# A change to a kernel

A Trainium2 kernel in raw Bass for eight cores. Each change is traced through the code before it is run; then its result is given, and at the end why.

## The inputs

The reference program's inputs, by name, type and shape, before any split over the cores:

~~~text
L0_attn_a_x: float32 [8, 2048, 1024]
L0_attn_a_W_in: float32 [1024, 4096]
L0_attn_a_conv_w: float32 [2048, 1, 4]
L0_attn_a_W_x: float32 [2048, 32]
L0_attn_a_W_dt: float32 [16, 2048]
L0_attn_a_b_dt: float32 [2048]
L0_attn_a_W_Bp: float32 [16, 2048]
L0_attn_a_D_param: float32 [2048]
L0_attn_a_W_out: float32 [2048, 1024]
L0_attn_b_W: float32 [2048, 1024]
L0_ffn_w_gate: int32 [3072, 1024]
L0_ffn_w_up: int32 [3072, 1024]
L0_ffn_w_down: int32 [1024, 3072]
~~~

## The kernel

This version passes the check below. Parts that the changes do not touch are left out, as marked.

~~~python
import math
import numpy as np
import ml_dtypes
import concourse.bass as bass
import concourse.mybir as mybir
from concourse.bass_utils import run_bass_kernel_spmd
F32 = mybir.dt.float32
BF16 = mybir.dt.bfloat16
I32 = mybir.dt.int32
AF = mybir.ActivationFunctionType
ALU = mybir.AluOpType
AX = mybir.AxisListType
P = 128
D = 1024
ND = 8
DI = 2048
NCI = 16
L = 2048
NT = 16
H = 3072
NH = 24
TCM = 512
NKM = L // TCM
NPAIR = NKM * 8
TCF = 512
NKF = L // TCF
EPS = 1e-5
BASE = 16512
TH_MIN = 1.0 - 2.0 * math.exp(-1e-4)
TH_MAX = 1.0 - 2.0 / math.e
def blocks(view, off, step, n, inner):
    return bass.AP(view.tensor, view.offset + off,
                   [list(view.ap[0]), [step, n], [1, inner]])
def build_nc():
    nc = bass.Bass("TRN2", target_bir_lowering=False)
    x_ext = nc.dram_tensor("x", [L, D], F32, kind="ExternalInput")
    w_in = nc.dram_tensor("w_in", [16 * P, 2048], F32, kind="ExternalInput")
    conv_wt = nc.dram_tensor("conv_wt", [P, 64], F32, kind="ExternalInput")
    w_x = nc.dram_tensor("w_x", [P, NCI * 48], F32, kind="ExternalInput")
    w_dt = nc.dram_tensor("w_dt", [17, DI], F32, kind="ExternalInput")
    w_bp = nc.dram_tensor("w_bp", [16, DI], F32, kind="ExternalInput")
    d_par = nc.dram_tensor("d_par", [P, 16], F32, kind="ExternalInput")
    w_out = nc.dram_tensor("w_out", [P, NCI * D], F32, kind="ExternalInput")
    wt_at = nc.dram_tensor("wt_at", [D, 2048], F32, kind="ExternalInput")
    wgu_i = nc.dram_tensor("wgu_i", [H, 2048], I32, kind="ExternalInput")
    wd_i = nc.dram_tensor("wd_i", [H, D], I32, kind="ExternalInput")
    ident_e = nc.dram_tensor("ident", [P, P], BF16, kind="ExternalInput")
    mask_e = nc.dram_tensor("mask", [P, P], F32, kind="ExternalInput")
    out_ext = nc.dram_tensor("out", [L, D], F32, kind="ExternalOutput")
    xs1 = nc.dram_tensor("xs1", [L, D], F32)
    xs2 = nc.dram_tensor("xs2", [L, D], F32)
    xs3 = nc.dram_tensor("xs3", [L, D], F32)
    wgu_c = nc.dram_tensor("wgu_c", [H, 2048], BF16)
    wd_c = nc.dram_tensor("wd_c", [H, D], BF16)
    def sb(name, off, cols, dt, rows=P):
        return nc.alloc_sbuf_tensor_at(name, [rows, cols], dt, offset=off)
    ident = sb("ident_s", BASE, 128, BF16)
    mask = sb("mask_s", BASE + 256, 128, F32)
    convw = sb("convw", BASE + 768, 64, F32)
    dpar = sb("dpar", BASE + 1024, 16, F32)
    carry = sb("carry", BASE + 1088, 16, F32)
    eps = sb("eps", BASE + 1152, 4, F32)
    ehalf = sb("ehalf", BASE + 1184, 4, F32)
    halo = sb("halo", BASE + 1216, 64, BF16)
    whl = sb("whl", BASE + 1344, 128, BF16)
    bns = sb("bns", BASE + 1632, 24, F32)
    fmv = sb("fmv", BASE + 1728, 8, F32)
    fsd = sb("fsd", BASE + 1760, 8, F32)
    frstd = sb("frstd", BASE + 1792, 8, F32)
    fnmr = sb("fnmr", BASE + 1824, 8, F32)
    amv = sb("amv", BASE + 1856, 32, F32)
    asd = sb("asd", BASE + 1984, 16, F32)
    arstd = sb("arstd", BASE + 2048, 16, F32)
    anmr = sb("anmr", BASE + 2112, 16, F32)
    aonepr = sb("aonepr", BASE + 2176, 16, F32)
    m4 = sb("m4", BASE + 2240, 8, F32)
    nmax = sb("nmax", BASE + 2272, 16, F32)
    rsum = sb("rsum", BASE + 2336, 16, F32)
    recip = sb("recip", BASE + 2400, 16, F32)
    F0 = BASE + 2560
    win = sb("win", F0, 32768, BF16)
    wout = sb("wout", F0 + 65536, 16384, BF16)
    xnt = [sb(f"xnt{i}", F0 + 98304 + i * 8192, 4096, BF16) for i in range(2)]
    u = sb("u", F0 + 114688, 8192, BF16)
    yb = sb("yb", F0 + 131072, 8192, BF16)
    th = [sb(f"th{i}", F0 + 147456 + i * 4096, 1024, F32) for i in range(2)]
    ub = [sb(f"ub{i}", F0 + 155648 + i * 4096, 1024, F32) for i in range(2)]
    diag = [sb(f"diag{i}", F0 + 163840 + i * 4096, 2048, BF16) for i in range(2)]
    xcr = [sb(f"xcr{i}", F0 + 172032 + i * 2080, 1040, BF16) for i in range(2)]
    sz = [sb(f"sz{i}", F0 + 176192 + i * 2048, 1024, BF16) for i in range(2)]
    xnb = [sb(f"xnb{i}", F0 + 180288 + i * 2048, 1024, BF16) for i in range(2)]
    wx = sb("wx", F0 + 184384, NCI * 48, BF16)
    xp = sb("xp", F0 + 185920, 512, BF16, rows=48)
    wdb = sb("wdb", F0 + 186944, 2048, BF16, rows=48)
    xt = [sb(f"xt{i}", F0 + 191040 + i * 4096, 1024, F32) for i in range(4)]
    win_stage = [sb(f"win_stage{i}", F0 + o, 2048, F32)
                 for i, o in enumerate((131072, 139264, 147456, 155648))]
    wgu = [sb(f"wgu{i}", F0 + i * 4096, 2048, BF16) for i in range(NH)]
    fxnt = xnt
    wd = [sb(f"wd{i}", F0 + 114688 + i * 2048, 1024, BF16) for i in range(NH)]
    hsb = [sb(f"hsb{i}", F0 + (163840 if i < 8 else 168000) + i * 1024, 512, BF16)
           for i in range(NH)]
    gs = [sb(f"gs{i}", F0 + 172032 + i * 2048, 512, F32) for i in range(2)]
    fxn = [sb(f"fxn{i}", F0 + 192576 + i * 2048, 1024, BF16) for i in range(2)]
    xr = [sb(f"xr{i}", F0 + 196672 + i * 4096, 1024, F32) for i in range(3)]
    wt = [sb(f"wt{i}", F0 + i * 16384, 8192, BF16) for i in range(2)]
    axnt = sb("axnt", F0 + 32768, 16384, BF16)
    kt = sb("kt", F0 + 65536, 16384, BF16)
    vt = sb("vt", F0 + 114688, 16384, BF16)
    probs = [sb(f"probs{i}", F0 + 147456 + i * 4096, 2048, BF16) for i in range(2)]
    probt = [sb(f"probt{i}", F0 + 155648 + i * 4096, 2048, BF16) for i in range(2)]
    ar = [sb("ar0", F0 + 106496, 1024, F32), sb("ar1", F0 + 110592, 1024, F32),
          sb("ar2", F0 + 172032, 1024, F32)]
    axn = [sb(f"axn{i}", F0 + 192576 + i * 2048, 1024, BF16) for i in range(2)]
    cr = [sb(f"cr{i}", F0 + o, 1024, F32)
          for i, o in enumerate((163840, 167936, 176192, 180288, 184384, 188480))] + ar
    ps_s = nc.alloc_psum_tensor("ps_s", [P, 4096], F32)
    psb = [ps_s[:, i * 512:(i + 1) * 512] for i in range(8)]
    tb = [psb[i].bitcast(BF16) for i in range(8)]
    def S(name):
        return nc.alloc_semaphore(name)
    d_const, d_mask, d_wx, d_wdb, d_wout = (S("d_const"), S("d_mask"), S("d_wx"), S("d_wdb"),
                                           S("d_wout"))
    d_win = [S(f"d_win{i}") for i in range(4)]
    d_wz = [S(f"d_wz{i}") for i in range(8)]
    d_x = [S(f"d_x{i}") for i in range(4)]
    d_mst = [S(f"d_mst{i}") for i in range(4)]
    d_wgc, d_wdc = S("d_wgc"), S("d_wdc")
    d_wgu = [S(f"d_wgu{i}") for i in range(8)]
    d_wd = [S(f"d_wd{i}") for i in range(8)]
    d_xr = [S(f"d_xr{i}") for i in range(3)]
    d_fst = [S(f"d_fst{i}") for i in range(3)]
    d_ar = [S(f"d_ar{i}") for i in range(3)]
    d_wt = [S(f"d_wt{i}") for i in range(2)]
    d_cr = [S(f"d_cr{i}") for i in range(9)]
    d_ast = [S(f"d_ast{i}") for i in range(9)]
    m_tr, m_xcmm, m_cv, m_zmm = S("m_tr"), S("m_xcmm"), S("m_cv"), S("m_zmm")
    m_xp, m_db, m_wo = S("m_xp"), S("m_db"), S("m_wo")
    m_sd, m_xcev, m_u, m_sz, m_th, m_a = (S("m_sd"), S("m_xcev"), S("m_u"), S("m_sz"),
                                          S("m_th"), S("m_a"))
    m_init, m_wincast, m_mv, m_xn, m_xnt = (S("m_init"), S("m_wincast"), S("m_mv"), S("m_xn"),
                                            S("m_xnt"))
    m_xpe, m_ub, m_clip, m_scan, m_y, m_res = (S("m_xpe"), S("m_ub"), S("m_clip"), S("m_scan"),
                                               S("m_y"), S("m_res"))
    m_diag, m_g = S("m_diag"), S("m_g")
    f_mv, f_sd, f_xn, f_tr, f_xnt = S("f_mv"), S("f_sd"), S("f_xn"), S("f_tr"), S("f_xnt")
    f_umm, f_silu, f_h = S("f_umm"), S("f_silu"), S("f_h")
    f_dn, f_res = S("f_dn"), S("f_res")
    a_mv, a_sd, a_st, a_xn, a_tr, a_xnt = (S("a_mv"), S("a_sd"), S("a_st"), S("a_xn"),
                                           S("a_tr"), S("a_xnt"))
    a_kmm, a_vmm, a_kev, a_vev = S("a_kmm"), S("a_vmm"), S("a_kev"), S("a_vev")
    a_sc, a_nmax, a_exp, a_xpn = S("a_sc"), S("a_nmax"), S("a_exp"), S("a_xpn")
    a_ptr, a_ptev, a_av, a_x3 = S("a_ptr"), S("a_ptev"), S("a_av"), S("a_x3")
    ptg = [sum((q + 8) // 8 for q in range(qi)) for qi in range(NT + 1)]
    def normed_in(f, c):
        return c in ((2, 3), (1, 2, 3))[f]
    LN2 = 8
    def ln_of(f, c, tt):
        return (LN2 + c * 4 if f else (c - 2) * 4) + tt
    ring = []
    for f in range(2):
        for c in range(NKF):
            if normed_in(f, c + 1):
                ring += [(f, "ln", c + 1, tt) for tt in range(4)]
            ring += [(f, "res", c, tt) for tt in range(4)]
    ring_at = {key: r for r, key in enumerate(ring)}
    stores = {}
    n_st = [0, 0, 0]
    for r, key in enumerate(ring):
        if key[1] == "res":
            n_st[r % 3] += 1
            stores[key] = n_st[r % 3]
    def tile_of(f, c, tt):
        return (f * NKF + c) * 4 + tt
    def stored(f, c):
        out = {}
        for cc in range(c + 1):
            for tt in range(4):
                r = ring_at[(f, "res", cc, tt)]
                out[r % 3] = stores[(f, "res", cc, tt)]
        return sorted(out.items())
    X_LN = (1, 2, 3, 5, 7, 9)
    X_RES = (4, 6, 8, 10)
    def sp_program(e):
        def load_gate_up(f, hi):
            n = f * NH + hi
            if n >= 8:
                e.wait_ge(d_wgu[n % 8], 16 * (n // 8))
            e.dma_start(wgu[hi][:], wgu_c[hi * P:(hi + 1) * P, :]).then_inc(d_wgu[n % 8], 16)
        def load_down(f, hi):
            n = f * NH + hi
            if n >= 8:
                e.wait_ge(d_wd[n % 8], 16 * (n // 8))
            e.dma_start(wd[hi][:], wd_c[hi * P:(hi + 1) * P, :]).then_inc(d_wd[n % 8], 16)
        def load_x(f, kind, c, tt):
            r = ring_at[(f, kind, c, tt)]
            if r >= 3:
                pf, pkind, pc, ptt = ring[r - 3]
                if pkind == "ln":
                    e.wait_ge(f_xn, ln_of(pf, pc, ptt) + 1)
                else:
                    e.wait_ge(d_fst[r % 3], 16 * stores[ring[r - 3]])
            t = c * 4 + tt
            src = xs1 if f == 0 else xs3
            e.dma_start(xr[r % 3][:], src[t * P:(t + 1) * P, :]).then_inc(d_xr[r % 3], 16)
        def load_chunk(f, c):
            if normed_in(f, c + 1):
                for tt in range(4):
                    load_x(f, "ln", c + 1, tt)
            for tt in range(4):
                load_x(f, "res", c, tt)
        def load_a(t):
            if t >= 3:
                e.wait_ge(a_xn, t - 2)
            e.dma_start(ar[t % 3][:], xs2[t * P:(t + 1) * P, :]).then_inc(d_ar[t % 3], 16)
        def load_core(q):
            if q >= 9:
                e.wait_ge(d_ast[q % 9], 16 * (q // 9))
            if q in (9, 10, 11, 12):
                e.wait_ge(f_xn, LN2 + q - 9 + 1)
            e.dma_start(cr[q % 9][:], xs2[q * P:(q + 1) * P, :]).then_inc(d_cr[q % 9], 16)
        for tt in range(2, 4):
            e.dma_start(xt[tt][:], x_ext[tt * P:(tt + 1) * P, :]).then_inc(d_x[tt], 16)
        e.dma_start(dpar[:], d_par[:]).then_inc(d_const, 16)
        for g in range(8):
            if g >= 4:
                e.wait_ge(m_wincast, g - 3)
            e.dma_start(win_stage[g % 4][:], w_in[g * P:(g + 1) * P, :]).then_inc(d_win[g % 4], 16)
        e.dma_start(mask[:], mask_e[:]).then_inc(d_mask, 16)
        for k in range(NKM):
            for tt in range(4):
                if k == 0:
                    e.wait_ge(m_xn, 4 + tt + 1)
                else:
                    e.wait_ge(d_mst[tt], 16 * k)
                t = 4 * ((k + 2) % 4) + tt
                src = x_ext if k < 2 else xs1
                e.dma_start(xt[tt][:], src[t * P:(t + 1) * P, :]).then_inc(d_x[tt], 16)
            for tt in range(4):
                e.wait_ge(m_xn, 4 * (k + 2) + tt + 1)
                t = 4 * k + tt
                e.dma_start(xt[tt][:], x_ext[t * P:(t + 1) * P, :]).then_inc(d_x[tt], 16)
            if k == 2:
                e.wait_ge(m_xcmm, NPAIR)
                e.wait_ge(d_wgc, 16 * NH)
                for hi in range(8):
                    load_gate_up(0, hi)
            elif k == 3:
                e.wait_ge(m_zmm, NPAIR)
                for hi in range(8, 16):
                    load_gate_up(0, hi)
            for tt in range(4):
                t = 4 * k + tt
                e.wait_ge(m_res, t + 1)
                e.dma_start(xs1[t * P:(t + 1) * P, :], xt[tt][:]).then_inc(d_mst[tt], 16)
        e.wait_ge(m_wo, NT)
        e.wait_ge(m_res, NT)
        e.wait_ge(m_g, NPAIR)
        for hi in range(16, NH):
            load_gate_up(0, hi)
        e.wait_ge(d_wdc, 16 * NH)
        for hi in range(NH):
            load_down(0, hi)
        for tt in range(4):
            e.wait_ge(d_mst[tt], 16 * NKM)
        for c in range(NKF - 1):
            load_chunk(0, c)
        for tt in range(3):
            load_x(0, "res", 3, tt)
        e.wait_ge(f_h, 4 * NH)
        for slot, n in stored(0, 2):
            e.wait_ge(d_fst[slot], 16 * n)
        for t in range(3):
            load_a(t)
        load_x(0, "res", 3, 3)
        for t in range(3, 12):
            load_a(t)
        for slot, n in stored(0, 3):
            e.wait_ge(d_fst[slot], 16 * n)
        for t in range(12, NT):
            load_a(t)
        for q in range(6):
            load_core(q)
        e.wait_ge(a_xn, NT)
        for q in range(6, 9):
            load_core(q)
        e.wait_ge(a_kmm, 32)
        e.wait_ge(a_vmm, 32)
        for hi in range(8):
            load_gate_up(1, hi)
        for q in range(9, NT):
            load_core(q)
        e.wait_ge(a_sc, NT)
        for hi in range(8, NH):
            load_gate_up(1, hi)
        e.wait_ge(a_av, NT)
        for hi in range(NH):
            load_down(1, hi)
        for s in range(9):
            e.wait_ge(d_ast[s], 16 * (2 if s < 7 else 1))
        for c in range(NKF):
            load_chunk(1, c)
        for slot, n in stored(1, 3):
            e.wait_ge(d_fst[slot], 16 * n)
    def pe_program(e):
        def m_transpose(j, tt):
            n = 4 * j + tt
            e.wait_ge(m_xn, n + 1)
            if n == 0:
                e.wait_ge(d_const, 16 * 3)
            if n >= 2:
                e.wait_ge(m_xnt, n - 1)
            if j >= 2:
                e.wait_ge(m_sz, 8 * (j - 1))
            for dj in range(ND):
                i = e.transpose(tb[4 + tt % 2][:, dj * P:(dj + 1) * P],
                                xnb[tt % 2][:, dj * P:(dj + 1) * P], ident[:])
            i.then_inc(m_tr, 1)
        def in_proj(k, slab, bank):
            for half in range(2):
                for dj in range(ND):
                    col = slab * 2048 + dj * 256 + half * P
                    i = e.matmul(psb[bank + half], win[:, col:col + P],
                                 xnt[k % 2][:, dj * TCM:(dj + 1) * TCM],
                                 start=(dj == 0), stop=(dj == ND - 1))
            return i
        def xc_pair(n):
            k, p = divmod(n, 8)
            if p == 0:
                e.wait_ge(m_xnt, 4 * k + 4)
                if k >= 2:
                    e.wait_ge(m_res, 4 * (k - 2) + 3)
            if k == 0:
                e.wait_ge(m_wincast, p + 1)
            if n >= 1:
                e.wait_ge(m_xcev, n)
            in_proj(k, p, 0).then_inc(m_xcmm, 1)
        def z_pair(n):
            k, p = divmod(n, 8)
            if k == 0:
                e.wait_ge(d_wz[p], 16)
            if n >= 1:
                e.wait_ge(m_sz, n)
            else:
                e.wait_ge(m_xnt, 8)
            in_proj(k, 8 + p, 4).then_inc(m_zmm, 1)
        def conv(n):
            k, p = divmod(n, 8)
            e.wait_ge(m_diag, n + 1)
            e.wait_ge(m_xcev, n + 1)
            if n >= 1:
                e.wait_ge(m_u, n)
            if p == 0 and k >= 2:
                e.wait_ge(m_res, 4 * (k - 2) + 4)
            for half in range(2):
                for hl in range(2):
                    for j in range(4):
                        col = ((half * 2 + hl) * 4 + j) * P
                        i = e.matmul(psb[2 + half], diag[n % 2][:, col:col + P],
                                     xcr[n % 2][:, half * 520 + 1 + j:half * 520 + 1 + j + TCM],
                                     start=(hl == 0 and j == 0), stop=(hl == 1 and j == 3))
            i.then_inc(m_cv, 1)
        def x_proj(k):
            e.wait_ge(m_u, 8 * k + 8)
            if k == 0:
                e.wait_ge(d_wx, 16)
            else:
                e.wait_ge(m_th, 16 * k)
            for ci in range(NCI):
                i = e.matmul(psb[6][0:48, :], wx[:, ci * 48:(ci + 1) * 48],
                             u[:, ci * TCM:(ci + 1) * TCM],
                             start=(ci == 0), stop=(ci == NCI - 1))
            i.then_inc(m_xp, 1)
        def dt_b(n, half):
            k, p = divmod(n, 8)
            ci = 2 * p + half
            if ci == 0:
                e.wait_ge(m_xpe, k + 1)
                if k == 0:
                    e.wait_ge(d_wdb, 32)
            if 2 * n + half:
                e.wait_ge(m_th, 2 * n + half)
                e.wait_ge(m_ub, 2 * n + half)
            e.matmul(psb[6], wdb[0:17, ci * P:(ci + 1) * P], xp[0:17, :], start=True, stop=True)
            e.matmul(psb[7], wdb[32:48, ci * P:(ci + 1) * P], xp[32:48, :],
                     start=True, stop=True).then_inc(m_db, 1)
        def out_proj(k, tt, c0, c1):
            t = 4 * k + tt
            if c0 == 0:
                if t == 0:
                    e.wait_ge(d_wout, 16 * 4)
                if tt < 2 and k == NKM - 1:
                    e.wait_ge(f_h, 7 + tt)
                elif tt == 0:
                    e.wait_ge(m_xcev, 8 * k + 16)
                elif tt == 1:
                    e.wait_ge(m_u, 8 * k + 16)
                if tt >= 2:
                    e.wait_ge(m_res, t - 1)
                elif t >= 4:
                    e.wait_ge(m_res, t - 2)
            for ci in range(c0, c1):
                if tt == 0 and ci % 2 == 0:
                    e.wait_ge(m_g, 8 * k + ci // 2 + 1)
                for half in range(2):
                    i = e.matmul(psb[2 * (tt % 2) + half],
                                 yb[:, ci * TCM + tt * P:ci * TCM + (tt + 1) * P],
                                 wout[:, ci * D + half * 512:ci * D + (half + 1) * 512],
                                 start=(ci == 0), stop=(ci == NCI - 1))
            if c1 == NCI:
                i.then_inc(m_wo, 1)
        def gate_up(f, c, hi):
            q = (f * NKF + c) * NH + hi
            if c == 0:
                n = f * NH + hi
                e.wait_ge(d_wgu[n % 8], 16 * (n // 8 + 1))
            if f == 0 and c == 0:
                if hi == 0:
                    e.wait_ge(m_xnt, 20)
                if hi in (0, 1):
                    e.wait_ge(m_res, 11 + hi)
                elif hi in (8, 9):
                    e.wait_ge(m_res, 15 + hi - 8)
            if q >= 2:
                e.wait_ge(f_h, q - 1)
            for gu in range(2):
                for dj in range(ND):
                    col = gu * 1024 + dj * P
                    i = e.matmul(psb[2 * (hi % 2) + gu], wgu[hi][:, col:col + P],
                                 fxnt[c % 2][:, dj * 512:(dj + 1) * 512],
                                 start=(dj == 0), stop=(dj == ND - 1))
            i.then_inc(f_umm, 1)
        for tt in range(4):
            m_transpose(0, tt)
        for p in range(8):
            xc_pair(p)
            if p >= 1:
                conv(p - 1)
            if p == 6:
                m_transpose(1, 0)
                m_transpose(1, 1)
        m_transpose(1, 2)
        m_transpose(1, 3)
        conv(7)
        z_pair(0)
        x_proj(0)
        for k in range(NKM):
            for p in range(8):
                n = 8 * k + p
                dt_b(n, 0)
                if n == 0:
                    xc_pair(8)
                else:
                    z_pair(n)
                dt_b(n, 1)
                if k + 1 < NKM:
                    if n:
                        xc_pair(n + 8)
                    if p >= 1:
                        conv(n + 7)
                else:
                    gate_up(0, 0, p)
            if k + 1 < NKM:
                conv(8 * k + 15)
            m_transpose(k + 2, 0)
            m_transpose(k + 2, 1)
            out_proj(k, 0, 0, 14)
# ... lines 468 to 474 left out
        def f_transpose(f, c, gi):
            for tt in (2 * gi, 2 * gi + 1):
                n = ln_of(f, c, tt)
                e.wait_ge(f_xn, n + 1)
                for dj in range(ND):
                    i = e.transpose(tb[4 + tt][:, dj * P:(dj + 1) * P],
                                    fxn[tt % 2][:, dj * P:(dj + 1) * P], ident[:])
                i.then_inc(f_tr, 1)
        def a_transpose(g):
            for t in (2 * g, 2 * g + 1):
                e.wait_ge(a_xn, t + 1)
                if t >= 2:
                    e.wait_ge(a_xnt, t - 1)
                else:
                    e.wait_ge(f_h, 4 * NH)
                for dj in range(ND):
                    i = e.transpose(tb[t % 2][:, dj * P:(dj + 1) * P],
                                    axn[t % 2][:, dj * P:(dj + 1) * P], ident[:])
                i.then_inc(a_tr, 1)
        def ffn(f):
            for c in range(NKF):
# ... lines 496 to 508 left out
                elif f == 0 and c == 0:
                    e.wait_ge(m_xnt, 24)
                    e.wait_ge(m_th, 2 * NPAIR)
                    e.wait_ge(m_ub, 2 * NPAIR)
                for tt in range(4):
                    t = tile_of(f, c, tt)
# ... lines 515 to 532 left out
        def kv_bank(b):
            if b >= 6:
                cc, j = divmod(b - 6, 16)
                if j < 8:
                    e.wait_ge(a_kev, cc * 8 + j + 1)
                else:
                    e.wait_ge(a_vev, cc * 8 + j - 8 + 1)
            elif b == 2:
                e.wait_ge(f_res, 16)
            return psb[2 + b % 6]
        def keys(c):
            e.wait_ge(a_xnt, 4 * c + 4)
            if c == 0:
                e.wait_ge(d_wt[0], 16 * 8)
            for jc in range(ND):
                bank = kv_bank(16 * c + jc)
                for dj in range(ND):
                    i = e.matmul(bank, wt[0][:, dj * 1024 + jc * P:dj * 1024 + (jc + 1) * P],
                                 axnt[:, dj * 2048 + c * 512:dj * 2048 + (c + 1) * 512],
                                 start=(dj == 0), stop=(dj == ND - 1))
                i.then_inc(a_kmm, 1)
        def values(c):
            if c == 0:
                e.wait_ge(d_wt[1], 16 * 8)
            for j in range(8):
                tt, half = 4 * c + j // 2, j % 2
                bank = kv_bank(16 * c + 8 + j)
                for dj in range(ND):
                    i = e.matmul(bank, axnt[:, dj * 2048 + tt * P:dj * 2048 + (tt + 1) * P],
                                 wt[1][:, dj * 1024 + half * 512:dj * 1024 + (half + 1) * 512],
                                 start=(dj == 0), stop=(dj == ND - 1))
                i.then_inc(a_vmm, 1)
# ... lines 565 to 636 left out
    def act_program(e):
        def m_sqrt(j):
            e.wait_ge(m_mv, 2 * j + 2)
            e.activation(fsd[:, 0:4], blocks(fmv[:], 1, 2, 4, 1), AF.Sqrt, bias=eps[:, 0:1]
                         ).then_inc(m_sd, 2)
        def xc_out(n):
            e.wait_ge(m_xcmm, n + 1)
            if n >= 2:
                e.wait_ge(m_cv, n - 1)
                e.wait_ge(m_diag, n)
            e.copy(blocks(xcr[n % 2][:], 4, 520, 2, TCM), ps_s[:, 0:1024]).then_inc(m_xcev, 1)
        def u_out(n):
            k, p = divmod(n, 8)
            e.wait_ge(m_cv, n + 1)
            if k >= 1:
                e.wait_ge(m_y, n - 7)
                if p == 0:
                    e.wait_ge(m_xp, k)
            e.activation(u[:, 2 * p * TCM:2 * (p + 1) * TCM], ps_s[:, 1024:2048], AF.Silu
                         ).then_inc(m_u, 1)
        def th_out(n, half):
            e.wait_ge(m_db, 2 * n + half + 1)
            if n == 0 and half == 0:
                e.wait_ge(m_wincast, 8)
            if n >= 2 and half == 0:
                e.wait_ge(m_g, n - 1)
            e.activation(th[n % 2][:, half * TCM:(half + 1) * TCM], psb[6], AF.Tanh, scale=0.5
                         ).then_inc(m_th, 1)
        def z_out(n):
            e.wait_ge(m_zmm, n + 1)
            if n >= 2:
                e.wait_ge(m_g, n - 1)
            e.activation(sz[n % 2][:], ps_s[:, 2048:3072], AF.Silu).then_inc(m_sz, 1)
        def decay(n):
            e.wait_ge(m_clip, n + 1)
            e.activation(th[n % 2][:], th[n % 2][:], AF.Ln, scale=-math.e / 2, bias=ehalf[:, 0:1]
                         ).then_inc(m_a, 1)
        def gate_out(f, c, hi):
            q = (f * NKF + c) * NH + hi
            e.wait_ge(f_umm, q + 1)
            if q >= 2:
                e.wait_ge(f_h, q - 1)
            e.activation(gs[hi % 2][:], psb[2 * (hi % 2)], AF.Silu, scale=1.0 / 127.0
                         ).then_inc(f_silu, 1)
        for tt in range(2):
            e.dma_start(xt[tt][:], x_ext[tt * P:(tt + 1) * P, :]).then_inc(d_x[tt], 16)
        e.dma_start(ident[:], ident_e[:]).then_inc(d_const, 16)
        e.dma_start(convw[:], conv_wt[:]).then_inc(d_const, 16)
        e.wait_ge(m_init, 1)
        for g in range(2):
            e.wait_ge(m_mv, g + 1)
            e.activation(fsd[:, 2 * g:2 * g + 2], blocks(fmv[:], 4 * g + 1, 2, 2, 1), AF.Sqrt,
                         bias=eps[:, 0:1]).then_inc(m_sd, 1)
        for tt in range(4):
            e.wait_ge(m_tr, tt + 1)
            e.copy(blocks(xnt[0][:], tt * P, TCM, ND, P), tb[4 + tt % 2]).then_inc(m_xnt, 1)
        for tt in range(4):
            e.wait_ge(m_xn, tt + 1)
            e.dma_start(xt[tt][:], x_ext[(4 + tt) * P:(5 + tt) * P, :]).then_inc(d_x[tt], 16)
        for p in range(8):
            xc_out(p)
# ... lines 698 to 701 left out
        u_out(7)
        for n in range(NPAIR):
            k, p = divmod(n, 8)
            if k + 1 < NKM and p >= 2:
# ... lines 706 to 719 left out
        def f_sqrt(f, c, gi):
            e.wait_ge(f_mv, ln_of(f, c, 0) // 2 + gi + 1)
            e.activation(fsd[:, 2 * gi:2 * gi + 2], blocks(fmv[:], 4 * gi + 1, 2, 2, 1), AF.Sqrt,
                         bias=eps[:, 0:1]).then_inc(f_sd, 1)
        def a_sqrt(g):
            e.wait_ge(a_mv, g + 1)
            e.activation(asd[:, 2 * g:2 * g + 2], blocks(amv[:], 4 * g + 1, 2, 2, 1), AF.Sqrt,
                         bias=eps[:, 0:1]).then_inc(a_sd, 1)
        def store(f, c, tt):
            r = ring_at[(f, "res", c, tt)]
            t = c * 4 + tt
            e.wait_ge(f_res, tile_of(f, c, tt) + 1)
            dst = xs2 if f == 0 else out_ext
            e.dma_start(dst[t * P:(t + 1) * P, :], xr[r % 3][:]).then_inc(d_fst[r % 3], 16)
        def ffn(f):
            for c in range(NKF):
                for hi in range(8 if f == 0 and c == 0 else 0, NH):
                    if f == 1 and c == 0 and hi == 0:
                        e.wait_ge(d_ast[8], 16)
                    gate_out(f, c, hi)
                    if normed_in(f, c + 1) and hi in (3, 11):
                        f_sqrt(f, c + 1, hi // 8)
                for tt in range(4):
                    if f == 0 and c == 3:
                        a_sqrt(tt)
                    store(f, c, tt)
        def attention():
# ... lines 747 to 757 left out
            for it in range(NT + 2):
# ... lines 759 to 768 left out
                if it == 6:
                    e.wait_ge(f_mv, LN2 // 2 + 2)
                    e.activation(fsd[:, 0:4], blocks(fmv[:], 1, 2, 4, 1), AF.Sqrt, bias=eps[:, 0:1]
                                 ).then_inc(f_sd, 2)
                if 1 <= it <= NT:
# ... lines 774 to 784 left out
    def dve_program(e):
        def mean_var(tiles, outs):
            for j in range(2):
                for half in range(2):
                    e.bn_stats(bns[:, j * 12 + half * 6:j * 12 + half * 6 + 6],
                               tiles[j][:, half * 512:(half + 1) * 512])
            e.drain()
            for j in range(2):
                i = e.bn_aggr(outs[j], bns[:, j * 12:j * 12 + 12])
            return i
        def m_stats(j, g):
            for tt in (2 * g, 2 * g + 1):
                e.wait_ge(d_x[tt], 16 * X_LN[j])
            mean_var(xt[2 * g:2 * g + 2], [fmv[:, 2 * tt:2 * tt + 2] for tt in (2 * g, 2 * g + 1)]
                     ).then_inc(m_mv, 1)
        def m_rstd(j, g, n):
            e.wait_ge(m_sd, 2 * j + g + n // 2)
            inv_sd(fmv, fsd, frstd, fnmr, 2 * g, n)
            e.drain()
        def m_norm(j, tt):
            n = 4 * j + tt
            if n >= 2:
                e.wait_ge(m_tr, n - 1)
            e.tensor_scalar(xnb[tt % 2][:], xt[tt][:], frstd[:, tt:tt + 1], fnmr[:, tt:tt + 1],
                            op0=ALU.mult, op1=ALU.add).then_inc(m_xn, 1)
        def m_evac(j, tt):
            e.wait_ge(m_tr, 4 * j + tt + 1)
            e.tensor_copy(blocks(xnt[j % 2][:], tt * P, TCM, ND, P), tb[4 + tt % 2]
                          ).then_inc(m_xnt, 1)
        def w_cast(g):
            e.wait_ge(d_win[g % 4], 16 * (g // 4 + 1))
            e.tensor_copy(win[:, g * 2048:(g + 1) * 2048], win_stage[g % 4][:]
                          ).then_inc(m_wincast, 1)
        def xp_out(k):
            e.wait_ge(m_xp, k + 1)
            e.tensor_copy(xp[0:16, :], psb[6][0:16, :])
            e.tensor_copy(xp[32:48, :], psb[6][32:48, :]).then_inc(m_xpe, 1)
        def ub_out(n, half):
            k, p = divmod(n, 8)
            ci = 2 * p + half
            e.wait_ge(m_db, 2 * n + half + 1)
            if half == 0:
                e.wait_ge(m_u, n + 1)
                if n >= 2:
                    e.wait_ge(m_g, n - 1)
            e.tensor_mul(ub[n % 2][:, half * TCM:(half + 1) * TCM],
                         u[:, ci * TCM:(ci + 1) * TCM], psb[7]).then_inc(m_ub, 1)
        def clip(n):
            e.wait_ge(m_th, 2 * n + 2)
            e.tensor_scalar(th[n % 2][:], th[n % 2][:], TH_MIN, TH_MAX, op0=ALU.max, op1=ALU.min
                            ).then_inc(m_clip, 1)
# ... lines 836 to 855 left out
        def m_residual(k, tt):
            t = 4 * k + tt
            e.wait_ge(d_x[tt], 16 * X_RES[k])
            e.wait_ge(m_wo, t + 1)
            for half in range(2):
                part = xt[tt][:, half * 512:(half + 1) * 512]
                i = e.tensor_add(part, part, psb[2 * (tt % 2) + half])
            i.then_inc(m_res, 1)
        def hidden(f, c, hi):
            e.wait_ge(f_silu, (f * NKF + c) * NH + hi + 1)
            e.tensor_mul(hsb[hi][:], gs[hi % 2][:], psb[2 * (hi % 2) + 1]).then_inc(f_h, 1)
        def f_stats(f, c, gi):
            rs = [ring_at[(f, "ln", c, 2 * gi + j)] for j in range(2)]
            for r in rs:
                e.wait_ge(d_xr[r % 3], 16 * (r // 3 + 1))
            mean_var([xr[r % 3] for r in rs],
                     [fmv[:, 2 * tt:2 * tt + 2] for tt in (2 * gi, 2 * gi + 1)]).then_inc(f_mv, 1)
        def inv_sd(mv, sdt, rs, nm, c0, n):
            e.reciprocal(rs[:, c0:c0 + n], sdt[:, c0:c0 + n])
            e.drain()
            return e.scalar_tensor_tensor(nm[:, c0:c0 + n], blocks(mv[:], 2 * c0, 2, n, 1), -1.0,
                                          rs[:, c0:c0 + n], op0=ALU.mult, op1=ALU.mult)
        def f_norm(f, c, gi):
            e.wait_ge(f_sd, ln_of(f, c, 0) // 2 + gi + 1)
            inv_sd(fmv, fsd, frstd, fnmr, 2 * gi, 2)
            e.drain()
            for j in range(2):
                tt = 2 * gi + j
                t = ln_of(f, c, tt)
                r = ring_at[(f, "ln", c, tt)]
                if t >= 2:
                    e.wait_ge(f_tr, t - 1)
                e.tensor_scalar(fxn[j][:], xr[r % 3][:], frstd[:, tt:tt + 1], fnmr[:, tt:tt + 1],
                                op0=ALU.mult, op1=ALU.add).then_inc(f_xn, 1)
        def f_evac(f, c, gi):
            for j in range(2):
                tt = 2 * gi + j
                e.wait_ge(f_tr, ln_of(f, c, tt) + 1)
                e.tensor_copy(blocks(fxnt[c % 2][:], tt * P, 512, ND, P), tb[4 + tt]
                              ).then_inc(f_xnt, 1)
        def a_stats(g):
            ts = (2 * g, 2 * g + 1)
            for t in ts:
                e.wait_ge(d_ar[t % 3], 16 * (t // 3 + 1))
            mean_var([ar[t % 3] for t in ts], [amv[:, 2 * t:2 * t + 2] for t in ts]
                     ).then_inc(a_mv, 1)
        def a_norm(g):
            e.wait_ge(a_sd, g + 1)
            inv_sd(amv, asd, arstd, anmr, 2 * g, 2)
            e.tensor_scalar_add(aonepr[:, 2 * g:2 * g + 2], arstd[:, 2 * g:2 * g + 2], 1.0)
            e.drain()
            for t in (2 * g, 2 * g + 1):
                if t >= 2:
                    e.wait_ge(a_tr, t - 1)
                else:
                    e.wait_ge(f_tr, LN2)
                e.tensor_scalar(axn[t % 2][:], ar[t % 3][:], arstd[:, t:t + 1], anmr[:, t:t + 1],
                                op0=ALU.mult, op1=ALU.add).then_inc(a_xn, 1)
        def a_evac(g):
            for t in (2 * g, 2 * g + 1):
                e.wait_ge(a_tr, t + 1)
                if t == 0:
                    e.wait_ge(f_umm, 4 * NH)
                e.tensor_copy(blocks(axnt[:], t * P, 2048, ND, P), tb[t % 2]).then_inc(a_xnt, 1)
        def residual(f, c, tt):
            t = tile_of(f, c, tt)
            r = ring_at[(f, "res", c, tt)]
            e.wait_ge(d_xr[r % 3], 16 * (r // 3 + 1))
            e.wait_ge(f_dn, t + 1)
            for half in range(2):
                i = e.scalar_tensor_tensor(xr[r % 3][:, half * 512:(half + 1) * 512],
                                           psb[4 + 2 * (tt % 2) + half], 1.0 / (127.0 * 127.0),
                                           xr[r % 3][:, half * 512:(half + 1) * 512],
                                           op0=ALU.mult, op1=ALU.add)
            i.then_inc(f_res, 1)
# ... lines 931 to 969 left out
        def attention():
            def keys_out(c, j):
                b = 16 * c + j
                e.wait_ge(a_kmm, 8 * c + j + 1)
                e.tensor_copy(kt[:, j * 2048 + c * 512:j * 2048 + (c + 1) * 512], psb[2 + b % 6]
                              ).then_inc(a_kev, 1)
# ... lines 976 to 988 left out
            for it in range(NT + 2):
                if it < NT:
# ... lines 991 to 995 left out
                    if q == 0:
                        e.wait_ge(d_mask, 16)
                    diag = ps_s[:, sbase + q * P:sbase + (q + 1) * P]
                    e.tensor_add(diag, diag, mask[:])
                    e.drain()
                    e.reduce_max(nmax[:, q:q + 1], ps_s[:, sbase:sbase + width], axis=AX.X,
# ... lines 1002 to 1008 left out
                            e.wait_ge(a_av, q - 1)
                        e.tensor_copy(probt[q % 2][:, g * 1024:g * 1024 + cnt * P],
                                      tb[6 + g][:, 0:cnt * P]).then_inc(a_ptev, 1)
                    e.reciprocal(recip[:, q:q + 1], rsum[:, q:q + 1])
                if it >= 2:
                    q = it - 2
                    e.wait_ge(a_av, q + 1)
                    e.wait_ge(a_xpn, q + 1)
                    e.drain()
                    for half in range(2):
                        t = cr[q % 9][:, half * 512:(half + 1) * 512]
                        i = e.scalar_tensor_tensor(t, psb[4 + half], recip[:, q:q + 1], t,
                                                   op0=ALU.mult, op1=ALU.add)
                    i.then_inc(a_x3, 1)
                if it == 5:
                    for tt in (0, 2):
                        e.drain()
                        mean_var(cr[tt:tt + 2], [fmv[:, 2 * j:2 * j + 2] for j in (tt, tt + 1)]
                                 ).then_inc(f_mv, 1)
                if it == 6:
                    e.wait_ge(f_sd, LN2 // 2 + 2)
                    inv_sd(fmv, fsd, frstd, fnmr, 0, 4)
                    e.drain()
                if 6 <= it <= 9:
                    tt = it - 6
                    if tt >= 2:
                        e.wait_ge(f_tr, LN2 + tt - 1)
                    else:
                        e.wait_ge(a_tr, 16)
                    e.tensor_scalar(fxn[tt % 2][:], cr[tt][:], frstd[:, tt:tt + 1],
                                    fnmr[:, tt:tt + 1], op0=ALU.mult, op1=ALU.add).then_inc(f_xn, 1)
                if 7 <= it <= 10:
                    tt = it - 7
                    e.wait_ge(f_tr, LN2 + tt + 1)
                    e.tensor_copy(blocks(fxnt[0][:], tt * P, 512, ND, P), tb[7]).then_inc(f_xnt, 1)
        e.memset(eps[:], EPS)
        e.memset(ehalf[:], math.e / 2)
        e.memset(carry[:], 0.0)
        e.memset(halo[:], 0.0)
        e.memset(xp[0:32, :], 1.0).then_inc(m_init, 1)
        m_stats(0, 0)
        e.drain()
        m_stats(0, 1)
        m_rstd(0, 0, 2)
        m_norm(0, 0)
        m_norm(0, 1)
        m_rstd(0, 1, 2)
        m_norm(0, 2)
        m_norm(0, 3)
        e.wait_ge(d_const, 16 * 3)
        for hl in range(2):
            dst = blocks(whl[:], 4 * hl, 8, NCI, 4)
            if hl == 0:
                e.tensor_copy(dst, blocks(convw[:], 0, 4, NCI, 4))
                e.drain()
            else:
                e.tensor_sub(dst, blocks(convw[:], 0, 4, NCI, 4), blocks(whl[:], 0, 8, NCI, 4)
                             ).then_inc(m_init, 1)
        for g in range(5):
            w_cast(g)
        m_stats(1, 0)
        e.drain()
        m_stats(1, 1)
        w_cast(5)
        m_rstd(1, 0, 4)
        m_norm(1, 0)
        m_norm(1, 1)
        w_cast(6)
        w_cast(7)
        m_evac(1, 0)
        m_norm(1, 2)
        m_evac(1, 1)
        m_norm(1, 3)
        m_evac(1, 2)
        m_evac(1, 3)
        xp_out(0)
        for k in range(NKM):
            for p in range(8):
                n = 8 * k + p
                ub_out(n, 0)
                ub_out(n, 1)
                clip(n)
                if p == 2:
                    m_stats(k + 2, 0)
                    e.drain()
                    m_stats(k + 2, 1)
                elif p == 4:
                    m_rstd(k + 2, 0, 4)
                    m_norm(k + 2, 0)
                    m_norm(k + 2, 1)
                scan(n)
                if k + 1 == NKM:
                    hidden(0, 0, p)
            m_evac(k + 2, 0)
            m_norm(k + 2, 2)
            m_evac(k + 2, 1)
            m_norm(k + 2, 3)
            if k + 1 < NKM:
                xp_out(k + 1)
            m_evac(k + 2, 2)
            m_evac(k + 2, 3)
            for tt in range(4):
                m_residual(k, tt)
        ffn(0)
        attention()
        ffn(1)
    def pool_program(e):
        def keep(n):
            p = n % 8
            e.wait_ge(m_xcev, n + 1)
            e.wait_ge(m_diag, n + 1)
            e.tensor_copy(blocks(halo[:], 8 * p + 1, 4, 2, 3),
                          blocks(xcr[n % 2][:], 513, 520, 2, 3))
        def taps(n):
            p = n % 8
            if n >= 2:
                e.wait_ge(m_cv, n - 1)
            e.tensor_copy(blocks(xcr[n % 2][:], 1, 520, 2, 3), blocks(halo[:], 8 * p + 1, 4, 2, 3))
            row = list(ident[:].ap[0])
            one = bass.AP(ident[:].tensor, ident[:].offset, [row, [0, 16], [1, P]])
            w = whl[:, 16 * p:16 * (p + 1)]
            each = bass.AP(w.tensor, w.offset, [list(w.ap[0]), [1, 16], [0, P]])
            e.tensor_mul(blocks(diag[n % 2][:], 0, P, 16, P), one, each).then_inc(m_diag, 1)
        def gated(n):
            k, p = divmod(n, 8)
            e.wait_ge(m_scan, n + 1)
            e.tensor_copy(carry[:, 2 * p:2 * p + 2], blocks(ub[n % 2][:], TCM - 1, TCM, 2, 1))
            e.wait_ge(m_y, n + 1)
            e.wait_ge(m_sz, n + 1)
            if n == 0:
                e.wait_ge(m_wincast, 8)
            if p == 0 and k >= 1:
                e.wait_ge(m_wo, 4 * k)
            e.tensor_mul(yb[:, 2 * p * TCM:2 * (p + 1) * TCM], th[n % 2][:], sz[n % 2][:]
                         ).then_inc(m_g, 1)
        e.dma_start(wx[:], w_x[:]).then_inc(d_wx, 16)
        e.dma_start(wdb[0:17, :], w_dt[:]).then_inc(d_wdb, 16)
        e.dma_start(wdb[32:48, :], w_bp[:]).then_inc(d_wdb, 16)
        e.wait_ge(m_init, 2)
        for p in range(8):
            if p >= 1:
                keep(p - 1)
            taps(p)
            if p in (3, 5):
                for g in range(4 * (p // 2 - 1), 4 * (p // 2)):
                    e.dma_start(win[:, (8 + g) * 2048:(9 + g) * 2048],
                                w_in[(8 + g) * P:(9 + g) * P, :]).then_inc(d_wz[g], 16)
        for g in range(4):
            e.dma_start(wout[:, g * 4096:(g + 1) * 4096], w_out[:, g * 4096:(g + 1) * 4096]
                        ).then_inc(d_wout, 16)
        for n in range(NPAIR):
            if n + 7 < NPAIR - 8:
                keep(n + 7)
            if n + 8 < NPAIR:
                taps(n + 8)
            for hi in range(2 * n, min(2 * n + 2, 2 * NH)):
                if hi < NH:
                    e.dma_start(wgu_c[hi * P:(hi + 1) * P, :], wgu_i[hi * P:(hi + 1) * P, :]
                                ).then_inc(d_wgc, 16)
                else:
                    lo = (hi - NH) * P
                    e.dma_start(wd_c[lo:lo + P, :], wd_i[lo:lo + P, :]).then_inc(d_wdc, 16)
            gated(n)
        e.wait_ge(f_umm, 4 * NH)
        for halfw in range(2):
            for dj in range(ND):
                e.dma_start(wt[halfw][:, dj * 1024:(dj + 1) * 1024],
                            wt_at[dj * P:(dj + 1) * P, halfw * 1024:(halfw + 1) * 1024]
                            ).then_inc(d_wt[halfw], 16)
    block = nc.Block()
    with block as b:
        b.sync(sp_program)
        b.tensor(pe_program)
        b.vector(dve_program)
        b.scalar(act_program)
        b.gpsimd(pool_program)
    return nc
_NC_CACHE = None
def kernel(L0_attn_a_x, L0_attn_a_W_in, L0_attn_a_conv_w, L0_attn_a_W_x,
           L0_attn_a_W_dt, L0_attn_a_b_dt, L0_attn_a_W_Bp, L0_attn_a_D_param,
           L0_attn_a_W_out, L0_attn_b_W, L0_ffn_w_gate, L0_ffn_w_up,
           L0_ffn_w_down):
    global _NC_CACHE
    x = np.ascontiguousarray(np.asarray(L0_attn_a_x, dtype=np.float32))
    w_in = np.ascontiguousarray(
        np.asarray(L0_attn_a_W_in, np.float32).reshape(ND, P, 2, 8, 256)
        .transpose(2, 3, 1, 0, 4).reshape(16 * P, 2048))
    conv_w = np.asarray(L0_attn_a_conv_w, np.float32).reshape(DI, 4)
    conv_wt = np.ascontiguousarray(
        conv_w.reshape(NCI, P, 4).transpose(1, 0, 2).reshape(P, NCI * 4))
    w_x = np.zeros((DI, 48), np.float32)
    w_x[:, 0:16] = np.asarray(L0_attn_a_W_x, np.float32)[:, 0:16]
    w_x[:, 32:48] = np.asarray(L0_attn_a_W_x, np.float32)[:, 16:32]
    w_x_pad = np.ascontiguousarray(
        w_x.reshape(NCI, P, 48).transpose(1, 0, 2).reshape(P, NCI * 48))
    w_dt = np.ascontiguousarray(np.concatenate(
        [np.asarray(L0_attn_a_W_dt, np.float32),
         np.asarray(L0_attn_a_b_dt, np.float32).reshape(1, DI)], axis=0))
    w_bp = np.ascontiguousarray(np.asarray(L0_attn_a_W_Bp, np.float32))
    d_par = np.ascontiguousarray(
        np.asarray(L0_attn_a_D_param, np.float32).reshape(NCI, P).T)
    w_out = np.ascontiguousarray(
        np.asarray(L0_attn_a_W_out, np.float32).reshape(NCI, P, D).transpose(1, 0, 2)
        .reshape(P, NCI * D))
    wt_at = np.ascontiguousarray(np.asarray(L0_attn_b_W, np.float32).T)
    wgu_i = np.ascontiguousarray(np.concatenate(
        [np.asarray(w, np.int32).reshape(NH, P, ND, P).transpose(0, 3, 2, 1).reshape(NH, P, 1024)
         for w in (L0_ffn_w_gate, L0_ffn_w_up)], axis=2).reshape(H, 2048))
    wd_i = np.ascontiguousarray(np.asarray(L0_ffn_w_down, np.int32).T)
    ident = np.eye(P).astype(ml_dtypes.bfloat16)
    mask = np.where(np.tril(np.ones((P, P), bool)), 0.0,
                    -1e30).astype(np.float32)
    if _NC_CACHE is None:
        _NC_CACHE = build_nc()
    nc = _NC_CACHE
    common = {
        "w_in": w_in, "conv_wt": conv_wt, "w_x": w_x_pad, "w_dt": w_dt,
        "w_bp": w_bp, "d_par": d_par, "w_out": w_out,
        "wt_at": wt_at, "wgu_i": wgu_i, "wd_i": wd_i,
        "ident": ident, "mask": mask,
    }
    in_maps = [dict(common, x=np.ascontiguousarray(x[c])) for c in range(8)]
    res = run_bass_kernel_spmd(nc, in_maps, core_ids=list(range(8)))
    return np.stack([r["out"] for r in res.results]).astype(np.float32)
~~~

## The check

Each version is built for the chip and then run in the instruction-level simulator with its race detector on. The run must end, and the outputs must be finite and agree with the reference within bounds. A version can fail by a data race, a semaphore race, a deadlock, NaN or inf, wrong values, a read of memory that it has not written, or a refusal by the build. The simulator fills memory that was never written with NaN and refuses most reads of bytes that still belong to an earlier tile. The race detector takes semaphore waits and drains, with what follows from them, as order. Queue order serves between TensorE's matmuls and transposes, except in the row-tile case below; on another engine it does not order a compute instruction's write after an earlier compute instruction's read, whatever the distance. It also counts as data races, when nothing orders them, two engines on one PSUM bank and 32-partition quadrant, reads included; two matmuls from different row tiles of one tiling mode into one bank and quadrant; and two Pool instructions in which different Q7 cores both read or both write the same 16 partitions, the cores being counted from each operand's start partition. A wait on an engine's compute instruction covers its earlier compute instructions. Most reads of SBUF or PSUM bytes last written under another tensor's name are refused, padding included.

## Change 1, to the kernel above

~~~diff
--- before.py
+++ after.py
@@ -50,6 +50,7 @@
     xs1 = nc.dram_tensor("xs1", [L, D], F32)
     xs2 = nc.dram_tensor("xs2", [L, D], F32)
     xs3 = nc.dram_tensor("xs3", [L, D], F32)
+    dg_c = nc.dram_tensor("dg_c", [8 * P, 2048], BF16)
     wgu_c = nc.dram_tensor("wgu_c", [H, 2048], BF16)
     wd_c = nc.dram_tensor("wd_c", [H, D], BF16)
     def sb(name, off, cols, dt, rows=P):
@@ -121,6 +122,7 @@
         return nc.alloc_semaphore(name)
     d_const, d_mask, d_wx, d_wdb, d_wout = (S("d_const"), S("d_mask"), S("d_wx"), S("d_wdb"),
                                            S("d_wout"))
+    d_dgst, d_dg = [S("d_dgst0"), S("d_dgst1")], [S("d_dg0"), S("d_dg1")]
     d_win = [S(f"d_win{i}") for i in range(4)]
     d_wz = [S(f"d_wz{i}") for i in range(8)]
     d_x = [S(f"d_x{i}") for i in range(4)]
@@ -227,7 +229,17 @@
                 e.wait_ge(m_wincast, g - 3)
             e.dma_start(win_stage[g % 4][:], w_in[g * P:(g + 1) * P, :]).then_inc(d_win[g % 4], 16)
         e.dma_start(mask[:], mask_e[:]).then_inc(d_mask, 16)
+        def load_diag(n):
+            if n < NPAIR:
+                if n == 8:
+                    e.wait_ge(d_dgst[0], 16 * 4)
+                    e.wait_ge(d_dgst[1], 16 * 4)
+                e.wait_ge(m_cv, n - 1)
+                p = n % 8
+                e.dma_start(diag[n % 2][:], dg_c[p * P:(p + 1) * P, :]).then_inc(d_dg[n % 2], 16)
         for k in range(NKM):
+            load_diag(8 * k + 8)
+            load_diag(8 * k + 9)
             for tt in range(4):
                 if k == 0:
                     e.wait_ge(m_xn, 4 + tt + 1)
@@ -236,7 +248,15 @@
                 t = 4 * ((k + 2) % 4) + tt
                 src = x_ext if k < 2 else xs1
                 e.dma_start(xt[tt][:], src[t * P:(t + 1) * P, :]).then_inc(d_x[tt], 16)
-            for tt in range(4):
+            for p in range(2, 6):
+                load_diag(8 * k + 8 + p)
+            for tt in range(2):
+                e.wait_ge(m_xn, 4 * (k + 2) + tt + 1)
+                t = 4 * k + tt
+                e.dma_start(xt[tt][:], x_ext[t * P:(t + 1) * P, :]).then_inc(d_x[tt], 16)
+            load_diag(8 * k + 14)
+            load_diag(8 * k + 15)
+            for tt in range(2, 4):
                 e.wait_ge(m_xn, 4 * (k + 2) + tt + 1)
                 t = 4 * k + tt
                 e.dma_start(xt[tt][:], x_ext[t * P:(t + 1) * P, :]).then_inc(d_x[tt], 16)
@@ -347,6 +367,8 @@
         def conv(n):
             k, p = divmod(n, 8)
             e.wait_ge(m_diag, n + 1)
+            if n >= 8:
+                e.wait_ge(d_dg[n % 2], 16 * ((n - 8) // 2 + 1))
             e.wait_ge(m_xcev, n + 1)
             if n >= 1:
                 e.wait_ge(m_u, n)
@@ -1123,12 +1145,20 @@
             p = n % 8
             if n >= 2:
                 e.wait_ge(m_cv, n - 1)
-            e.tensor_copy(blocks(xcr[n % 2][:], 1, 520, 2, 3), blocks(halo[:], 8 * p + 1, 4, 2, 3))
+            i = e.tensor_copy(blocks(xcr[n % 2][:], 1, 520, 2, 3),
+                              blocks(halo[:], 8 * p + 1, 4, 2, 3))
+            if n >= 8:
+                i.then_inc(m_diag, 1)
+                return
+            if n >= 2:
+                e.wait_ge(d_dgst[n % 2], 16 * (n // 2))
             row = list(ident[:].ap[0])
             one = bass.AP(ident[:].tensor, ident[:].offset, [row, [0, 16], [1, P]])
             w = whl[:, 16 * p:16 * (p + 1)]
             each = bass.AP(w.tensor, w.offset, [list(w.ap[0]), [1, 16], [0, P]])
             e.tensor_mul(blocks(diag[n % 2][:], 0, P, 16, P), one, each).then_inc(m_diag, 1)
+            e.wait_ge(m_diag, n + 1)
+            e.dma_start(dg_c[p * P:(p + 1) * P, :], diag[n % 2][:]).then_inc(d_dgst[n % 2], 16)
         def gated(n):
             k, p = divmod(n, 8)
             e.wait_ge(m_scan, n + 1)
~~~

### Trace

1. Hunks in order.
   - A DRAM tensor `dg_c` [1024, 2048] BF16 is added.
   - Semaphore pairs `d_dgst` and `d_dg` are added, by parity of n.
   - SP gains `load_diag(n)`, which copies `dg_c` block p into `diag[n % 2]`. It is called for 8k+8 and 8k+9 before the first x loads, for 8k+10 to 8k+13 after them, and for 8k+14 and 8k+15 between the second x loads, which are split two and two.
   - `conv(n)` gains a `d_dg` wait for n >= 8.
   - Pool `taps(n)` for n >= 8 only copies the halo and increments `m_diag`. For n < 8 it builds the diagonal, waits for it and stores it; n >= 2 first waits on `d_dgst`.

2. Operands. The store and the load are BF16 on both sides, [128, 2048], 4096 bytes per partition, with partitions in dim 0. There is no cast, so SP may issue the load and Pool the store. No SBUF is added. Four semaphores join fewer than the 256 on the core, of which some are reserved. `diag` inside DVE's `attention` is a separate local name, and `dg_c` row p*128 ends at 1024 for p = 7.

3. Pool, n = 0 to 7: can the store read an unfinished product? `tensor_mul` carries `then_inc(m_diag, 1)`, and `e.wait_ge(m_diag, n + 1)` stands before the DMA. The Trainium skill's GPSIMD page says a completed Pool write has landed in SBUF and that a wait on its semaphore is the required fence. That wait covers all eight cores. The operand `ident` is covered by `m_init >= 2`, which DVE raises after `d_const >= 48`.

4. Can Pool rewrite `diag` while a store still reads it? n = 2 waits `d_dgst[0] >= 16`, n = 3 waits `d_dgst[1] >= 16`, and n = 7 waits `d_dgst[1] >= 48`, so the preceding store of that parity has finished. The old `m_cv >= n - 1` still covers conv(n-2). Only one store per semaphore is in flight, so the DMA page's warning about two transfers sharing a semaphore does not bite.

5. DRAM read after write. Load 8 waits for both `d_dgst` at 64: four even stores (0, 2, 4, 6) and four odd (1, 3, 5, 7), 16 each. All eight blocks have landed before SP issues any load. Later loads follow on the same sequencer. The blocks depend on p alone, since `whl` is indexed by `16 * p`, so reusing them gives the same bits.

6. Loads against SBUF users. Load 8 waits `m_cv >= 7`, so conv(6), the last reader of `diag[0]`, is done, and the store of n = 6 is done by the 64. Load 9 waits `m_cv >= 8`, conv(7). Load 20 waits 19, conv(18). Load 31 waits 30, conv(29). The Pool product no longer writes for n >= 8, so no third writer remains.

7. `d_dg` counts. conv(8) and conv(9) wait 16, conv(10) waits 32, conv(31) waits 16*(23//2+1) = 192, the twelfth odd load. Could load 10 help fill the 16 that conv(8) awaits? It issues after `m_cv >= 9`, which conv(8) raises after its own wait. At most one load per semaphore is in flight.

8. Does moving `m_diag` to the halo copy break its other waiters? `xc_out(n)` waits `m_diag >= n`, that is taps(n-1), issued after keep(n-2), the reader of columns 513 to 515. The wait covers earlier Pool work, so that read is finished. `keep(n)` waits `m_diag >= n + 1`, the very copy that read the halo it overwrites. taps(n+8) reads what keep(n) wrote: its `m_cv >= n + 7` means conv(n+6), which waited taps(n+6), later than keep(n). For conv(n), taps columns 1 to 3 are covered by `m_diag >= n + 1` as well.

9. Deadlock on SP at k = 0. Loads 8 and 9 need conv(7). PE reaches it after `m_transpose(1, 3)`, whose norms use x tiles that ACT loaded and win stages that SP issued earlier. None needs an SP action after load 9. The first x loads then pass on `m_xn >= 5..8`. Load 10 needs conv(8) at p = 1, and load 13 needs conv(11) at p = 4. DVE's `m_stats(2, ·)` at p = 2 needs x loads that precede load 10, so it is not starved.

10. The split x loads. SP then waits `m_xn >= 9` and 10, raised by DVE at p = 4, before issuing load 14. DVE at n = 4 needs dt_b(4, ·), earlier on PE than conv(14) at p = 7. conv(12) and conv(13) use loads 12 and 13, already issued. Load 14 needs conv(12), p = 5; load 15 needs conv(13), p = 6. The waits `m_xn >= 11` and 12 come from norms after DVE's loop and follow load 15. Had all four x loads preceded loads 14 and 15, DVE would stall on conv(14) through `m_u`; the split removes that cycle. ACT's `m_sqrt` position is left out.

11. Across the turn. Before load 16, SP waits `m_res >= 4` and issues the stores. conv(16) is at p = 1 of k = 1. Could `m_res` 4 need conv(16)? DVE runs `m_residual(0, 3)` before `ub_out(8, 0)`, and `dt_b(8, 1)` on PE waits `m_ub >= 17`, which only that `ub_out` gives. So out_proj(0, 3) must be issued before `dt_b(8, 1)`, ahead of conv(16), even with PE lines left out. Those residuals need pairs 0 to 7 and, through `xp_out(1)`, conv(15), whose load is issued. k = 2 repeats this with loads 24 to 31; at k = 3, `n < NPAIR` drops every call. `X_LN` and `X_RES` counts stand, because the loads of each `xt[tt]` keep their order.

12. Aliases. `hsb[0..7]` and part of `hsb[8+]` share the 163840 to 172032 range with `diag`. `hidden(0, 0, 0)` follows `f_silu`, after `gate_up(0, 0, 0)` at k = 3, issued on PE behind conv(31). That conv waited for the last odd load, conv(30) for the last even. The DMA writes and PE reads are thus ordered before DVE's writes. `win_stage` ends at 163840 and does not overlap.

13. Weighing. The riskiest new access is SP's DMA write into `diag[n % 2]`, closed by `e.wait_ge(m_cv, n - 1)`, with the two `d_dgst` waits at n == 8 covering the stores. The riskiest ordering is SP's queue, closed by the split in step 10. The forecast is a pass; the remaining doubt lies in the unprinted ACT loop.

Verdict before the run: it passes the check (chance of passing: 89 in 100).

### Result

The version passed the check. It also gave the right result on a Trainium2 chip.

## Why change 1 passed

A near version failed with a semaphore race:

~~~text
SemaphoreRace: Pool (I-14066) waits for semaphore $105 d_dgst >= 16, which can be met by Pool (I-14053) (incremented it to 16) and also by Pool (I-14060) (incremented it to 32): on hardware the wait may pass after either.
~~~

From that version to this one:

~~~diff
--- before.py
+++ after.py
@@ -123,5 +123,5 @@
     d_const, d_mask, d_wx, d_wdb, d_wout = (S("d_const"), S("d_mask"), S("d_wx"), S("d_wdb"),
                                            S("d_wout"))
-    d_dgst, d_dg = S("d_dgst"), [S("d_dg0"), S("d_dg1")]
+    d_dgst, d_dg = [S("d_dgst0"), S("d_dgst1")], [S("d_dg0"), S("d_dg1")]
     d_win = [S(f"d_win{i}") for i in range(4)]
     d_wz = [S(f"d_wz{i}") for i in range(8)]
@@ -233,5 +233,6 @@
             if n < NPAIR:
                 if n == 8:
-                    e.wait_ge(d_dgst, 16 * 8)
+                    e.wait_ge(d_dgst[0], 16 * 4)
+                    e.wait_ge(d_dgst[1], 16 * 4)
                 e.wait_ge(m_cv, n - 1)
                 p = n % 8
@@ -1151,5 +1152,5 @@
                 return
             if n >= 2:
-                e.wait_ge(d_dgst, 16 * (n - 1))
+                e.wait_ge(d_dgst[n % 2], 16 * (n // 2))
             row = list(ident[:].ap[0])
             one = bass.AP(ident[:].tensor, ident[:].offset, [row, [0, 16], [1, P]])
@@ -1158,5 +1159,5 @@
             e.tensor_mul(blocks(diag[n % 2][:], 0, P, 16, P), one, each).then_inc(m_diag, 1)
             e.wait_ge(m_diag, n + 1)
-            e.dma_start(dg_c[p * P:(p + 1) * P, :], diag[n % 2][:]).then_inc(d_dgst, 16)
+            e.dma_start(dg_c[p * P:(p + 1) * P, :], diag[n % 2][:]).then_inc(d_dgst[n % 2], 16)
         def gated(n):
             k, p = divmod(n, 8)
~~~

The riskiest place is Pool's reuse of `diag[n % 2]` while the store of its old contents may still be in flight, and the count that proves that store finished. The line that keeps it right is `e.wait_ge(d_dgst[n % 2], 16 * (n // 2))`, with the store's `then_inc(d_dgst[n % 2], 16)`. At n = 2 only the n = 0 store has been issued on `d_dgst[0]`; at n = 7 the stores of 1, 3 and 5 give 48. Each wait therefore asks for everything issued on its semaphore so far.

The near version had one `d_dgst` and waited `16 * (n - 1)`. At n = 2 that is 16 with the stores of n = 0 and n = 1 both issued, which matches the message: one wait for 16, two DMAs that can meet it. Only n = 2 asks for 16, and only those two stores stand before it on Pool. The Trainium skill's DMA page gives the rule: two DMAs in flight on one semaphore can fill the count before the first has landed, so one semaphore per in-flight slot. On the chip the product could then overwrite `diag[0]` under an unfinished store; that harm was not run.

SP's two waits for 64 cover all eight stores before load 8, and `e.wait_ge(m_cv, n - 1)` keeps each load behind conv(n-2). The version also gave the right result on the chip.

The trace in hindsight. The forecast was right. Step 4 decided it: it counted `d_dgst[0] >= 16` at n = 2 and `d_dgst[1] >= 48` at n = 7, and saw "Only one store per semaphore is in flight", which is the property the near version lacked. Step 5's 64 and 64 and step 7's 192 for the twelfth odd load recount correctly. Two details are false, and neither touches the verdict. Step 10 says that without the split DVE would stall on conv(14) through `m_u`, but at k = 0 `ub_out` asks for at most `m_u >= 8`, which conv(7) gives. The cycle would run through `m_evac(2, 0)`, which waits `m_tr >= 9` from `m_transpose(2, 0)`, behind conv(14) and conv(15) on PE. Step 12 puts part of `hsb[8+]` on `diag`, but `hsb[8]` starts at 168000 + 8192 = 176192, past the end of `diag` at 172032; only `hsb[0..7]` alias it. Step 10 left `m_sqrt`'s position to unprinted lines, and step 11 reasons around PE lines that are not printed; the pass settles in the simulator that the queues do not lock.

To carry over. When a buffer is rewritten in turn with DMA stores out of it, check that every increment a semaphore wait does not count is ordered after the wait or after the increments that it counts; with two stores in flight, give each slot its own semaphore.
